# A change to a kernel

A Trainium2 kernel in raw Bass. Each change is traced through the code before it is run; then its result is given, and at the end why.

## The inputs

From the reference program:

~~~python
kernel_name = 'mk_hybrid_d1_jaxref_r4_e774d6'
~~~

The reference program's inputs, by name, type and shape:

~~~text
L0_attn_a_x: float32 [8, 2048, 256]
L0_attn_a_in_proj_w: float32 [512, 256]
L0_attn_a_sel_proj_w: float32 [2072, 256]
L0_attn_a_out_proj_w: float32 [256, 512]
L0_attn_a_A_log: float32 [8]
L0_attn_a_dt_bias: float32 [8]
L0_attn_a_rms_weight: float32 [512]
L0_attn_b_in_w: float32 [256, 768]
L0_attn_b_in_b: float32 [768]
L0_attn_b_short_w: float32 [768, 3]
L0_attn_b_short_b: float32 [768]
L0_attn_b_mlp_w1: float32 [3, 64]
L0_attn_b_mlp_b1: float32 [64]
L0_attn_b_mlp_w2: float32 [64, 64]
L0_attn_b_mlp_b2: float32 [64]
L0_attn_b_mlp_w3: float32 [64, 64]
L0_attn_b_mlp_b3: float32 [64]
L0_attn_b_mlp_wo: float32 [64, 256]
L0_attn_b_freq: float32 [1, 64]
L0_attn_b_filt_bias: float32 [256]
L0_attn_b_out_w: float32 [256, 256]
L0_attn_b_out_b: float32 [256]
L0_ffn_W_r: float32 [256, 256]
L0_ffn_W_k: float32 [256, 256]
L0_ffn_W_v: float32 [256, 256]
L0_ffn_mu_r: float32 [256]
L0_ffn_mu_k: float32 [256]
~~~

## The kernel

This version passes the check below. Parts that the changes do not touch are left out, as marked.

~~~python
import numpy as np
import concourse.bass as bass
from concourse import mybir
from contextlib import ExitStack
F32 = mybir.dt.float32
BF16 = mybir.dt.bfloat16
F32R = mybir.dt.float32r
ALU = mybir.AluOpType
ACT = mybir.ActivationFunctionType
BATCH, SEQ, DIM = 8, 2048, 256
HEADS, HEAD_U, STATE = 8, 64, 128
TOK = 128
CHUNKS = SEQ // TOK
TILES = BATCH * CHUNKS
COLS = TILES * HEADS
KT = DIM // 128
# ... lines 17 to 19 left out
LN_EPS, RMS_EPS = 1e-5, 1e-6
# ... lines 21 to 27 left out
def wait(eng, sem, value):
    if isinstance(value, int) and value <= 0:
        return
    eng.wait_ge(sem, value)
def over(ap, n):
    return ap.unsqueeze(len(ap.shape)).broadcast_to(list(ap.shape) + [n])
def normalise_tokens(nc, ctx, t):
    sb = lambda name, shape, dt=F32: ctx.enter_context(nc.sbuf_tensor(name, shape, dt))
    ps = lambda name, shape, dt=F32: ctx.enter_context(nc.psum_tensor(name, shape, dt))
    sem = lambda name: ctx.enter_context(nc.semaphore(name))
    w_scal = sb("w_scal", [128, KT, 24])
    xg = sb("xg", [128, 2, 4, DIM])
    xn = sb("xn_g", [128, 4, DIM])
    stats = sb("stats_g", [128, 4, 6])
    mean_var = sb("mean_var_g", [128, 4, 2])
    var_eps = sb("var_eps_g", [128, 4])
    rstd = sb("rstd_g", [128, 4])
    xt = sb("xt_g", [128, 4, KT, TOK])
    p_tr = [ps(f"p_tr{k}", [128, 4 * TOK]) for k in range(KT)]
# ... lines 47 to 53 left out
    with nc.Block() as block:
        @block.sync
        def _(sp):
            sp.dma_start(w_scal[:, :, :], t["w_scal"].rearrange("(k p) n -> p k n", p=128)).then_inc(w_in, 16)
            def load(g, par):
                wait(sp, xn_ready, 2 * g + par - 1)
                sp.dma_start(xg[:, par, :, :], t["x"][bass.ds((2 * g + par) * 4 * TOK, 4 * TOK), :]
                             .rearrange("(q p) c -> p q c", p=128)).then_inc(x_in[par], 16)
# ... lines 62 to 67 left out
        def _(pool):
# ... lines 69 to 95 left out
                g_.tensor_tensor(rstd[:, :], var_eps[:, :], t["minus_half"][:, 0:4], ALU.pow).then_inc(rstd_ready, 1)
# ... lines 97 to 100 left out
        def _(dve):
# ... lines 102 to 126 left out
        def _(pe):
# ... lines 128 to 151 left out
        def _(act):
# ... lines 153 to 169 left out
def scan_parameters(nc, ctx, t):
    sb = lambda name, shape, dt=F32: ctx.enter_context(nc.sbuf_tensor(name, shape, dt))
    sem = lambda name: ctx.enter_context(nc.semaphore(name))
# ... lines 173 to 183 left out
    with nc.Block() as block:
        @block.sync
        def _(sp):
# ... lines 187 to 192 left out
        def _(dve):
# ... lines 194 to 269 left out
        def _(act):
            s_ = nc.scalar
# ... lines 272 to 288 left out
        def _(pe):
# ... lines 290 to 302 left out
                nc.tensor.matmul(pp[1][:, c], t["after"][:, :], arr["a"][:, c], start=True, stop=True)
                last = nc.tensor.matmul(pp[3][:, c], t["ones"][:, :], arr["a"][:, c], start=True, stop=True)
            last.then_inc(pe_done, 1)
def long_filter(nc, ctx, t):
    sb = lambda name, shape, dt=F32: ctx.enter_context(nc.sbuf_tensor(name, shape, dt))
    sem = lambda name: ctx.enter_context(nc.semaphore(name))
# ... lines 309 to 317 left out
    with nc.Block() as block:
        @block.sync
        def _(sp):
# ... lines 321 to 329 left out
        def _(pe):
# ... lines 331 to 348 left out
        def _(dve):
# ... lines 350 to 374 left out
        def _(act):
# ... lines 376 to 378 left out
def mixer_and_first_ffn(nc, ctx, t):
    sb = lambda name, shape, dt=F32: ctx.enter_context(nc.sbuf_tensor(name, shape, dt))
    W4 = GROUP * STATE
    H64 = GROUP * HEAD_U
    ident, ident_b, upto, after, mask = t["ident"], t["ident_b"], t["upto"], t["after"], t["mask"]
# ... lines 384 to 388 left out
    w_r, w_k, w_v, mu = t["w_r_sb"], t["w_k_sb"], t["w_v_sb"], t["mu_sb"]
    stage = sb("stage", [128, KT, 2560])
    keep = sb("keep", [128, TILES + 1])
# ... lines 392 to 407 left out
    xn = [sb(f"xn_{n}", [128, DIM]) for n in "12"]
    stats, mean_var, var_eps, rstd = ([sb(f"{what}_{n}", [128, w]) for n in "12"] for what, w in
                                      (("stats", 6), ("mean_var", 2), ("var_eps", 1), ("rstd", 1)))
    xT = sb("xT", [128, KT, TOK + 1])
    dx, x_r, x_k = sb("dx", [128, KT, TOK]), sb("x_r", [128, KT, TOK]), sb("x_k", [128, KT, TOK])
    tanh_r, k_pos, k_sq, gated = sb("tanh_r", [128, DIM]), sb("k_pos", [128, 256]), sb("k_sq", [128, KT, TOK]), sb("gated", [128, DIM])
# ... lines 414 to 417 left out
    bank = [ctx.enter_context(nc.psum_tensor(f"bank{k}", [128, 512], F32)) for k in range(8)]
    p_bc, p_tr, p_arg, p_gram, p_y, p_post = bank[0:2], bank[2:4], bank[4], bank[5], bank[6], bank[7]
# ... lines 420 to 427 left out
    def wait_for(eng, step, i):
        each = 16 if step.startswith(("load", "store")) else 1
        wait(eng, s[step], min(i + 1, TILES) * each if isinstance(i, int) else (i + 1) * each)
# ... lines 431 to 434 left out
    def bank_read(eng, bank, step, i):
        at = [name for name, _, _ in bank].index(step)
        lag = bank[at][1]
        if isinstance(i, int):
            for n, (name, other, reader) in enumerate(bank):
                if name != step:
                    wait_for(eng, reader, i + lag - other - (1 if n > at else 0))
        else:
            _, other, reader = bank[at - 1]
            wait_for(eng, reader, i + (lag - other - (0 if at else 1)))
# ... lines 445 to 452 left out
    LAGS = 4
    def rounds(eng, body):
        def some(it):
            def on(lag, step, *args):
                if 0 <= it - lag < TILES:
                    step(it - lag, *args)
            return on
        for it in range(LAGS + 1):
            body(some(it))
        with eng.Fori(LAGS + 1, TILES) as it:
            body(lambda lag, step, *args: step(it - lag if lag else it, *args))
        for it in range(TILES, TILES + LAGS):
            body(some(it))
    with nc.Block() as block:
        @block.sync
        def _(sp):
            by_k = lambda name: t[name].rearrange("(k p) n -> p k n", p=128)
            for dst, src in ((stage[:, :, 0:2048], by_k("w_bc")), (stage[:, :, 2048:2560], by_k("w_u")), (w_out[:, :, :], by_k("w_out")),
                             (rms_w[:, :], t["rms_w"]), (in_b[:, :], t["in_b"]), (short[:, :, :], t["short"]), (mu[:, :, :], t["mu"]),
                             (in_w[:, :, :], by_k("in_w")), (w_r[:, :, :], by_k("w_r")), (w_k[:, :, :], by_k("w_k")), (w_v[:, :, :], by_k("w_v"))):
                sp.dma_start(dst, src).then_inc(s["weights_in"], 16)
            at = lambda n: n if isinstance(n, int) else sp.snap(n)
# ... lines 475 to 478 left out
            def load_xnT(i):
                block_at, this = at(i * (TOK * DIM)), at(i * 1)
                wait(sp, s["split_rest"], this)
                sp.dma_start(xnT_raw[:, :, :], flat["xnT_dram"][bass.ds(block_at, TOK * DIM)]
                             .rearrange("(p k n) -> p k n", p=128, k=KT)).then_inc(s["load_xnT"], 16)
            def load_early(i):
                early_at, this = at(i * P_ALL), at(i * 1)
                for user in ("turn_b0", "turn_c0", "turn_b1", "turn_c1", "steps0", "steps1"):
                    wait(sp, s[user], this)
                sp.dma_start(early[:, :], flat["params_dram"][:, bass.ds(early_at, P_EARLY)]).then_inc(s["load_early"], 16)
            def load_late(i):
                late_at, this = at(i * P_ALL + P_EARLY), at(i * 1)
                wait(sp, s["carry_state"], this)
                wait(sp, s["take_y1"], this)
                sp.dma_start(late[:, :], flat["params_dram"][:, bass.ds(late_at, P_ALL - P_EARLY)]).then_inc(s["load_late"], 16)
            def load_x(j):
                block_at, this = at(j * (TOK * DIM)), at(j * 1)
                wait(sp, s["residual1"], this)
                sp.dma_start(x_in[:, :], flat["x"][bass.ds(block_at, TOK * DIM)].rearrange("(p c) -> p c", p=TOK)).then_inc(s["load_x"], 16)
            def store_x2(j):
                block_at, nxt = at(j * (TOK * DIM)), at(j + 1)
                wait(sp, s["residual2"], nxt)
                sp.dma_start(flat["x2_dram"][bass.ds(block_at, TOK * DIM)].rearrange("(p c) -> p c", p=TOK), x2[:, :]).then_inc(s["store_x2"], 16)
            def store_conv(j):
                tok_at, nxt = at(j * TOK), at(j + 1)
                wait(sp, s["short_filter"], nxt)
                sp.dma_start(flat["x0T_dram"][:, :, bass.ds(tok_at, TOK)], conv[:, 0:KT, :]).then_inc(s["store_x0"], 16)
                sp.dma_start(flat["vxT_dram"][:, :, bass.ds(tok_at, TOK)], vx[:, :, :]).then_inc(s["store_vx"], 16)
            def body(on):
                on(0, load_xnT)
                on(1, load_late)
                on(0, load_early)
                on(4, store_conv)
                on(2, load_x)
                on(3, store_x2)
            rounds(sp, body)
            for step in ("store_x2", "store_x0", "store_vx"):
                wait_for(sp, step, TILES - 1)
        @block.tensor
        def _(pe):
            mm, tp = nc.tensor.matmul, nc.tensor.transpose
# ... lines 520 to 599 left out
            def xn_over(j):
                wait_for(pe, "norm1", j)
                bank_read(pe, BANK_7, "xn_over", j)
                for k in range(KT):
                    last = tp(p_post[:, k * TOK:(k + 1) * TOK], xn[0][:, k * 128:(k + 1) * 128], ident[:, :])
                last.then_inc(s["xn_over"], 1)
            def receptance_key(j):
                wait_for(pe, "shift_mix", j)
                bank_read(pe, BANK_7, "receptance_key", j)
                for e in range(KT):
                    for k in range(KT):
                        mm(p_post[:, DIM + e * TOK:DIM + (e + 1) * TOK], w_k[:, k, e * 128:(e + 1) * 128], x_k[:, k, :],
                           start=(k == 0), stop=(k == KT - 1))
                for k in range(KT):
                    last = mm(p_post[:, 0:DIM], x_r[:, k, :], w_r[:, k, :], start=(k == 0), stop=(k == KT - 1))
                last.then_inc(s["receptance_key"], 1)
            def value(j):
                wait_for(pe, "r_and_k", j)
                bank_read(pe, BANK_7, "value", j)
                for k in range(KT):
                    last = mm(p_post[:, 0:DIM], k_sq[:, k, :], w_v[:, k, :], start=(k == 0), stop=(k == KT - 1))
                last.then_inc(s["value"], 1)
            def body(on):
                on(0, project_bc, 0, 1)
                on(0, project_bc, 0, 0)
                on(4, widen, 1)
                on(1, gram, 0)
                on(1, turn_over, 1, 1)
                on(1, turn_over, 1, 0)
                on(3, xn_over)
                on(0, project_bc, 1, 1)
                on(0, decay_logs, 0)
                on(1, gram, 1)
                on(3, receptance_key)
                on(1, outputs, 0)
                on(2, y_over)
                on(0, project_bc, 1, 0)
                on(3, value)
                on(1, new_state)
                on(0, turn_over, 0, 1)
                on(2, project_out)
                on(1, outputs, 1)
                on(0, turn_over, 0, 0)
                on(3, x2n_over)
                on(0, project_u)
                on(3, widen, 0)
                on(0, decay_logs, 1)
            rounds(pe, body)
        @block.scalar
        def _(act):
            s_ = nc.scalar
            def split_xnT(i):
# ... lines 652 to 654 left out
                s_.copy(xnT[0][:, :, :], xnT_raw[:, :, :]).then_inc(s["split_hi"], 1)
            def exponentials(i, g):
                wait_for(act, f"logs{g}", i)
                wait_for(act, f"mix{g}", i - 1)
                s_.activation(decay[g][:, :], p_arg[:, :], ACT.Exp).then_inc(s[f"exp{g}"], 1)
            def copy_turned(i, g, c):
# ... lines 661 to 664 left out
                s_.copy(turned_t[g][c][:, :], p_tr[c][:, :]).then_inc(s[f"copy_{BC[c]}{g}"], 1)
# ... lines 666 to 670 left out
            def copy_yT(j):
                wait_for(act, "y_over", j)
                wait_for(act, "project_out", j - 1)
                s_.copy(yT[:, :], p_post[:, :]).then_inc(s["copy_yT"], 1)
            def copy_x2T(j):
                wait_for(act, "x2n_over", j)
                wait_for(act, "widen1", j - 1)
                s_.copy(x2T[:, :, :], halves(p_post[:, 0:DIM])).then_inc(s["copy_x2T"], 1)
# ... lines 679 to 688 left out
            def copy_xT(j):
                wait_for(act, "xn_over", j)
                s_.copy(xT[:, :, 1:TOK + 1], halves(p_post[:, 0:DIM])).then_inc(s["copy_xT"], 1)
            def r_and_k(j):
                wait_for(act, "receptance_key", j)
                wait_for(act, "value", j - 1)
                wait_for(act, "residual2", j - 1)
                s_.activation(k_pos[:, :], p_post[:, DIM:512], ACT.Relu)
                act.drain()
                s_.activation(k_sq[:, :, :], halves(k_pos[:, :]), ACT.Square)
                s_.activation(tanh_r[:, :], p_post[:, 0:DIM], ACT.Tanh, scale=0.5).then_inc(s["r_and_k"], 1)
# ... lines 700 to 703 left out
            def body(on):
                on(0, split_xnT)
                on(4, take_up, 0)
                on(4, take_up, 1)
                on(1, exponentials, 1)
                on(3, copy_xT)
                on(1, copy_turned, 1, 0)
                on(1, copy_turned, 1, 1)
                on(2, square_y)
                on(3, r_and_k)
                on(0, exponentials, 0)
                on(2, copy_yT)
                on(0, copy_turned, 0, 1)
                on(3, copy_x2T)
                on(0, copy_turned, 0, 0)
            rounds(act, body)
        @block.gpsimd
        def _(pool):
# ... lines 722 to 741 left out
            def split_xnT(i):
                wait_for(pool, "split_hi", i)
                g_.tensor_tensor(xnT[1][:, :, :], xnT_raw[:, :, :], xnT[0][:, :, :].bitcast(F32), ALU.subtract).then_inc(s["split_rest"], 1)
# ... lines 745 to 751 left out
            def add_turned(i, g, c):
# ... lines 753 to 756 left out
                g_.tensor_tensor(turned[g][c][:, :], rot1[c][:, :], rot2[c][:, :], ALU.add).then_inc(s[f"turn_{BC[c]}{g}"], 1)
# ... lines 758 to 761 left out
            def add_own(i, g):
                pool.drain()
                wait_for(pool, f"exp{g}", i)
                g_.tensor_tensor(decay[g][:, :], decay[g][:, :], own[g][:, :], ALU.add).then_inc(s[f"own{g}"], 1)
# ... lines 766 to 772 left out
            def scan_rstd(j):
# ... lines 774 to 777 left out
                g_.tensor_tensor(y_rstd[:, :], ms_eps[:, :], t["minus_half"][:, 0:1], ALU.pow).then_inc(s["scan_rstd"], 1)
            def layer_rstd(j, n):
                wait_for(pool, f"residual{n}", j)
                g_.tensor_tensor(rstd[n - 1][:, :], var_eps[n - 1][:, :], t["minus_half"][:, 0:1], ALU.pow).then_inc(s[f"rstd{n}"], 1)
            def body(on):
                on(0, split_xnT)
                on(1, own_diagonal, 0)
                on(1, add_own, 0)
                on(0, masked_steps, 0)
                on(1, own_diagonal, 1)
                on(0, add_turned, 0, 1)
                on(1, decay_values)
                on(2, scan_rstd)
                on(0, masked_steps, 1)
                on(1, add_own, 1)
                on(3, layer_rstd, 2)
                on(0, add_turned, 0, 0)
                on(0, add_turned, 1, 1)
                on(1, fade_state)
                on(2, layer_rstd, 1)
                on(0, add_turned, 1, 0)
            rounds(pool, body)
        @block.vector
        def _(dve):
# ... lines 802 to 823 left out
            def take_y(i, g):
# ... lines 825 to 830 left out
                v_.tensor_tensor(y[:, g * H64:(g + 1) * H64], p_y[:, 0:H64], y_from[g][:, :], ALU.add).then_inc(s[f"take_y{g}"], 1)
            def carry_state(i):
                wait_for(dve, "fade", i)
                wait_for(dve, "new_state", i)
                v_.tensor_tensor(state[:, :], p_state[:, :], state[:, :], ALU.add).then_inc(s["carry_state"], 1)
            def norm(src, n):
# ... lines 837 to 840 left out
                v_.tensor_scalar(var_eps[n - 1][:, :], mean_var[n - 1][:, 1:2], LN_EPS, None, ALU.add).then_inc(s[f"residual{n}"], 1)
            def normalised(j, src, n):
                wait_for(dve, f"rstd{n}", j)
                wait_for(dve, "xn_over" if n == 1 else "x2n_over", j - 1)
                v_.tensor_scalar(xn[n - 1][:, :], src, mean_var[n - 1][:, 0:1], rstd[n - 1][:, :],
                                 ALU.subtract, ALU.mult).then_inc(s[f"norm{n}"], 1)
# ... lines 847 to 855 left out
            def shift_mix(j):
                wait_for(dve, "copy_xT", j)
                wait_for(dve, "receptance_key", j - 1)
                v_.tensor_tensor(dx[:, :, :], xT[:, :, 1:TOK + 1], xT[:, :, 0:TOK], ALU.subtract)
                dve.drain()
                for k in range(KT):
                    for which, dst in enumerate((x_r, x_k)):
                        last = v_.scalar_tensor_tensor(out=dst[:, k, :], in0=dx[:, k, :], scalar=mu[:, which, k:k + 1],
                                                       in1=xT[:, k, 0:TOK], op0=ALU.mult, op1=ALU.add)
                last.then_inc(s["shift_mix"], 1)
            def residual2(j):
                wait_for(dve, "value", j)
                wait_for(dve, "r_and_k", j)
# ... lines 869 to 884 left out
            def carry_up(j):
                v_.tensor_scalar(up[:, :, 0:2], up[:, :, TOK:TOK + 2], keep[:, bass.ds(j, 1)], None, ALU.mult).then_inc(s["carry_up"], 1)
            dve.wait_ge(s["weights_in"], 16 * 11)
            dve.wait_ge(s["setup"], 1)
            def body(on):
                on(1, gate_values)
                on(0, rotate, 0, 1)
                on(0, rotate, 0, 0)
                on(1, weigh_gram, 0)
                on(3, shift_mix)
                on(4, short_filter)
                on(1, take_y, 0)
                on(0, rotate, 1, 1)
                on(3, residual2)
                on(1, weigh_gram, 1)
                on(3, carry_up)
                on(3, lambda j: normalised(j, x2[:, :], 2))
                on(2, residual1)
                on(0, rotate, 1, 0)
                on(1, carry_state)
                on(1, take_y, 1)
                on(2, lambda j: normalised(j, x1[:, :], 1))
            rounds(dve, body)
def long_convolution(nc, ctx, t):
    sb = lambda name, shape, dt=F32: ctx.enter_context(nc.sbuf_tensor(name, shape, dt))
    sem = lambda name: ctx.enter_context(nc.semaphore(name))
    U, Q, SLOTS = 4, 4, 8
    ident = t["ident"]
# ... lines 913 to 921 left out
    yv = [sb(f"yv{p}", [128, U, TOK]) for p in range(Q)]
    pst = lambda name: ctx.enter_context(nc.psum_tensor(name, [128, 512], F32))
    p_sig, p_y, p_back = [pst(f"p_sig{p}") for p in range(2)], [pst(f"p_yc{p}") for p in range(2)], [pst(f"p_back{p}") for p in range(2)]
    skip_in = sem("skip_in")
    toep_in = [sem(f"toep_in{u}") for u in range(SLOTS)]
    quad_in, yv_out = [sem(f"quad_in{p}") for p in range(Q)], [sem(f"yv_out{p}") for p in range(Q)]
    sig_over, sig_ready, conv_ready, ys_ready, back_ready, yv_ready = (
        sem("sig_over"), sem("sig_ready"), sem("conv_ready"), sem("ys_ready"), sem("back_ready"), sem("yv_ready"))
    upper_by = {eng: sem(f"upper_by_{eng}") for eng in PARTS}
    def copy_upper(eng, name, copy, it, place):
        slot, (a, b) = place % SLOTS, PARTS[name]
        eng.wait_ge(toep_in[slot], 16 * (Q * U // SLOTS * it + place // SLOTS) + 16)
        copy(toep[slot][HALF:, a:b], toep[slot][0:HALF, a + HALF:b + HALF]).then_inc(upper_by[name], 1)
# ... lines 935 to 938 left out
    with nc.Block() as block:
        @block.sync
        def _(sp):
            at = lambda n: n if isinstance(n, int) else sp.snap(n)
            sp.dma_start(skip[:, :], t["filt_bias"].partition_broadcast(128)).then_inc(skip_in, 16)
            def quad(it, q):
# ... lines 945 to 947 left out
                for u in range(U):
                    wait(sp, conv_ready, frees[u])
# ... lines 950 to 959 left out
        def _(act):
            at = lambda n: n if isinstance(n, int) else act.snap(n)
            flat = {n: t[n].rearrange("c t n -> (c t n)") for n in ("vxT_dram", "x0T_dram", "yT_dram")}
            QUAD = U * TILES * TOK
            rows = lambda name, off: flat[name][bass.ds(off, QUAD)].rearrange("(u t n) -> t u n", u=U, t=TILES)
            def fetch(off, q, frees):
                wait(act, yv_ready, frees)
                act.dma_start(vt[q][:, :, :], rows("vxT_dram", off)).then_inc(quad_in[q], 16)
                act.dma_start(x0t[q][:, :, :], rows("x0T_dram", off)).then_inc(quad_in[q], 16)
            def store(off, q, done):
                wait(act, yv_ready, done)
                act.dma_start(rows("yT_dram", off), yv[q][:, :, :]).then_inc(yv_out[q], 16)
            def copy_signal(n, p):
                act.wait_ge(sig_over, n + 1)
                wait(act, conv_ready, n - 1)
                nc.scalar.copy(sig[p][:, :], p_sig[p][:, 0:TILES]).then_inc(sig_ready, 1)
            def copy_sums(n, p):
                wait(act, conv_ready, n + 1)
                wait(act, back_ready, n - 1)
                nc.scalar.copy(ys[p][:, :], p_y[p][:, 0:TILES]).then_inc(ys_ready, 1)
            def body(it, first=False, last=False):
                for q in range(Q):
                    for u in range(U):
                        n = Q * U * it + U * q + u
                        copy_signal(n, u % 2)
                        place = U * q + u + AHEAD
                        if not (last and place >= Q * U):
                            copy_upper(act, "act", nc.scalar.copy, it, place)
                        if not (first and q == 0 and u == 0):
                            copy_sums(n - 1, (u - 1) % 2)
                        if u == 2 and not (first and q == 0):
                            off, off_next, done = at((Q * it + q - 1) * QUAD), at((Q * it + q + Q - 1) * QUAD), at((Q * it + q) * U)
                            slot = (q - 1) % Q
                            store(off, slot, done)
                            if not (last and q > 0):
                                fetch(off_next, slot, done)
            for q in range(Q):
                fetch(q * QUAD, q, 0)
            for place in range(AHEAD):
                copy_upper(act, "act", nc.scalar.copy, 0, place)
            body(0, first=True)
            with act.Fori(1, ITERS - 1) as it:
                body(it)
            body(ITERS - 1, last=True)
            copy_sums(DIM - 1, 1)
            store((Q * ITERS - 1) * QUAD, Q - 1, DIM)
# ... lines 1006 to 1008 left out
        def _(pe):
            mm, tp = nc.tensor.matmul, nc.tensor.transpose
            def signal_over(it, q, u):
# ... lines 1012 to 1014 left out
                wait(pe, sig_ready, n - 1)
                tp(p_sig[u % 2][:, 0:TILES], vt[q][:, u, :], ident[:, :]).then_inc(sig_over, 1)
            def convolve(it, q, u):
# ... lines 1018 to 1021 left out
                wait(pe, ys_ready, n - 1)
                p = u % 2
                for lag in range(CHUNKS):
                    last = mm(by_seq(p_y[p][:, 0:TILES])[:, :, lag:], toep[(U * q + u) % SLOTS][:, lag * TOK:(lag + 1) * TOK],
                              by_seq(sig[p][:, :])[:, :, 0:CHUNKS - lag], start=(lag == 0), stop=(lag == CHUNKS - 1))
                last.then_inc(conv_ready, 1)
            def back_over(it, q, u):
                n = Q * U * it + U * q + u
                pe.wait_ge(ys_ready, n + 1)
                wait(pe, yv_ready, n - 1)
                tp(p_back[u % 2][:, 0:TOK], ys[u % 2][:, :], ident[:, :]).then_inc(back_ready, 1)
            def body(it, first=False):
                for q in range(Q):
                    for u in range(U):
                        nxt = (it, q, u + 1) if u + 1 < U else (it, q + 1, 0) if q + 1 < Q else (it + 1, 0, 0)
                        prev = (it, q, u - 1) if u else (it, q - 1, U - 1) if q else (it - 1, Q - 1, U - 1)
                        if not (first == "last" and q == Q - 1 and u == U - 1):
                            signal_over(*nxt)
                        convolve(it, q, u)
                        if not (first is True and q == 0 and u == 0):
                            back_over(*prev)
            signal_over(0, 0, 0)
            body(0, first=True)
            with pe.Fori(1, ITERS - 1) as it:
                body(it)
            body(ITERS - 1, first="last")
            back_over(ITERS - 1, Q - 1, U - 1)
        @block.vector
        def _(dve):
            v_ = nc.vector
            def skip_and_gate(it, q, u):
                n = Q * U * it + U * q + u
                channel = at_n(n)
                if u == 0:
                    dve.wait_ge(quad_in[q], 32 * it + 32)
                    wait(dve, yv_out[q], 16 * it)
                dve.wait_ge(back_ready, n + 1)
                v_.scalar_tensor_tensor(out=skipped[u % 2][:, :], in0=vt[q][:, u, ::-1], scalar=skip[:, bass.ds(channel, 1)],
                                        in1=p_back[u % 2][:, 0:TOK], op0=ALU.mult, op1=ALU.add)
                dve.drain()
                v_.tensor_tensor(yv[q][:, u, :], skipped[u % 2][:, :], x0t[q][:, u, :], ALU.mult).then_inc(yv_ready, 1)
            at_n = lambda n: n if isinstance(n, int) else dve.snap(n)
            dve.wait_ge(skip_in, 16)
            def body(it, last=False):
                for q in range(Q):
                    for u in range(U):
                        place = U * q + u + AHEAD
                        if not (last and place >= Q * U):
                            copy_upper(dve, "dve", nc.vector.tensor_copy, it, place)
                        skip_and_gate(it, q, u)
            for place in range(AHEAD):
                copy_upper(dve, "dve", nc.vector.tensor_copy, 0, place)
            body(0)
            with dve.Fori(1, ITERS - 1) as it:
                body(it)
# ... lines 1077 to 1112 stand in the diff
            at = lambda n: n if isinstance(n, int) else sp.snap(n)
            yflat, xflat, oflat = (t["yT_dram"].rearrange("(k p) t n -> p k (t n)", p=128), t["x2_dram"].rearrange("r c -> (r c)"),
# ... lines 1115 to 1254 stand in the diff
        for n in ("ident", "upto", "after", "ones", "nxt", "wrap"):
            t[n] = const(n)
        t["mask"], t["ident_b"] = const("mask", BF16), const("ident_b", BF16)
        t["minus_half"] = ctx.enter_context(nc.sbuf_tensor("minus_half", [128, 4], F32))
        t["xnT_dram"] = nc.dram_tensor("xnT_dram", (TILES, 128, KT, TOK), F32, kind="Internal").ap()
        t["params_dram"] = nc.dram_tensor("params_dram", (128, TILES, P_ALL), F32, kind="Internal").ap()
        t["taps_dram"] = nc.dram_tensor("taps_dram", (DIM, TOK - 1 + SEQ), F32, kind="Internal").ap()
        with ExitStack() as early:
            t["scal"] = early.enter_context(nc.sbuf_tensor("scal", [128, TILES, 24], F32))
            with ExitStack() as c:
                normalise_tokens(nc, c, t)
            with ExitStack() as c:
                scan_parameters(nc, c, t)
        with ExitStack() as c:
            long_filter(nc, c, t)
        t["x2_dram"] = nc.dram_tensor("x2_dram", (TILES * TOK, DIM), F32, kind="Internal").ap()
        for n in ("x0T_dram", "vxT_dram", "yT_dram"):
            t[n] = nc.dram_tensor(n, (DIM, TILES, TOK), F32, kind="Internal").ap()
        keepers = lambda name, shape: ctx.enter_context(nc.sbuf_tensor(name, shape, F32))
        for n in ("w_r", "w_k", "w_v"):
            t[n + "_sb"] = keepers(n + "_sb", [128, KT, DIM])
        t["mu_sb"] = keepers("mu_sb", [128, 2, KT])
        with ExitStack() as c:
            mixer_and_first_ffn(nc, c, t)
        with ExitStack() as c:
            long_convolution(nc, c, t)
        with ExitStack() as c:
            project_and_second_ffn(nc, c, t)
_OWN = ("x", "w_scal", "dt_bias", "A_log", "pos", "mlp_w1", "mlp_w2", "mlp_w3", "mlp_wo", "freq_b", "decay",
        "w_u", "w_bc", "w_out", "rms_w", "w_r", "w_k", "w_v", "mu", "in_w", "in_b", "short", "filt_bias", "out_w", "out_b")
def kernel(**inputs):
    import numpy as _np
    import concourse.bacc as _bacc
    from concourse import mybir as _mybir
    from concourse.bass_utils import run_bass_kernel_spmd as _run
    nc = _bacc.Bacc("TRN2", target_bir_lowering=False, num_devices=1)
    a = {k.replace("L0_", "").replace("attn_", ""): _np.asarray(v) for k, v in inputs.items()}
# ... lines 1292 to 1299 left out
    arrays = {
        "x": a["a_x"].reshape(TILES * TOK, DIM),
# ... lines 1302 to 1309 left out
        "w_r": a["ffn_W_r"].T, "w_k": a["ffn_W_k"].T, "w_v": a["ffn_W_v"].T,
        "mu": _np.stack([a["ffn_mu_r"].reshape(KT, 128).T, a["ffn_mu_k"].reshape(KT, 128).T], axis=1),
        "in_w": a["b_in_w"], "in_b": a["b_in_b"].reshape(-1, 128).T,
        "short": _np.concatenate([a["b_short_w"].reshape(6, 128, 3), a["b_short_b"].reshape(6, 128, 1)], axis=2).transpose(1, 0, 2),
        "filt_bias": a["b_filt_bias"], "out_w": a["b_out_w"], "out_b": a["b_out_b"],
    }
    arrays = {n: _np.ascontiguousarray(arrays[n]) for n in _OWN}
    t = {n: nc.dram_tensor("arg_" + n, v.shape, _mybir.dt.from_np(v.dtype), kind="ExternalInput").ap() for n, v in arrays.items()}
    t["out"] = nc.dram_tensor("out", (TILES * TOK, DIM), F32, kind="ExternalOutput").ap()
    build(nc, t)
    r = _run(nc, [{"arg_" + n: v for n, v in arrays.items()}], core_ids=[0])
    return r.results[0]["out"].reshape(BATCH, SEQ, DIM)
~~~

## The check

Each version is built for the chip and then run in the instruction-level simulator with its race detector on. The run must end, and the outputs must be finite and agree with the reference within bounds. A version can fail by a data race, a semaphore race, a deadlock, NaN or inf, wrong values, a read of memory that it has not written, or a refusal by the build. The simulator fills memory that was never written with NaN and refuses most reads of bytes that still belong to an earlier tile.

## Change 1, to the kernel above

~~~diff
--- before.py
+++ after.py
@@ -1077,36 +1077,44 @@
             body(ITERS - 1, last=True)
 def project_and_second_ffn(nc, ctx, t):
     sb = lambda name, shape, dt=F32: ctx.enter_context(nc.sbuf_tensor(name, shape, dt))
-    names = ("weights2_in proj_ready x3_ready rstd3_ready var3_ready xn3_ready xn3T_ready xT3_done mixed3 rk3_ready tanh_done "
-             "k3_done v3_ready y_ready3 setup3 x2b_ready").split()
+    two = lambda name, shape: [sb(f"{name}_{p}", shape) for p in range(2)]
+    names = ("weights2_in setup2 bias2 project2 add2 rstd2nd norm2nd xn2nd_over copy2nd_xT first_column difference mix2nd "
+             "receptance_key2 r_and_k2 value2 output2").split()
     s = {n: ctx.enter_context(nc.semaphore(n)) for n in names}
-    R = 4
-    load_in = [ctx.enter_context(nc.semaphore(f"load{u}")) for u in range(R)]
-    stored = [ctx.enter_context(nc.semaphore(f"stored{u}")) for u in range(R)]
+    R, SLOTS = 8, 4
+    load_in = [ctx.enter_context(nc.semaphore(f"load{u}")) for u in range(SLOTS)]
+    stored = [ctx.enter_context(nc.semaphore(f"stored{u}")) for u in range(SLOTS)]
     ident = t["ident"]
     w_r, w_k, w_v, mu = t["w_r_sb"], t["w_k_sb"], t["w_v_sb"], t["mu_sb"]
     out_w, out_b = sb("out_w", [128, KT, DIM]), sb("out_b", [128, DIM])
-    keep = sb("keep3", [128, TILES + 1])
-    yv = [sb(f"yvT{u}", [128, KT, TOK]) for u in range(R)]
+    keep = sb("keep3", [128, TILES])
+    yv = [sb(f"yvT{u}", [128, KT, TOK]) for u in range(SLOTS)]
     x3 = [sb(f"x3_{u}", [128, DIM]) for u in range(R)]
-    mean_var = [sb(f"mean_var3_{u}", [128, 2]) for u in range(R)]
-    stats, var_eps, rstd = sb("stats3", [128, 6]), [sb(f"var_eps3_{p}", [128, 1]) for p in range(2)], [sb(f"rstd3_{p}", [128, 1]) for p in range(2)]
-    xn = sb("xn3", [128, DIM])
-    xT = sb("xT3", [128, KT, TOK + 1])
-    dx = sb("dx3", [128, KT, TOK])
-    x_r, x_k = [sb(f"x_r3_{p}", [128, KT, TOK]) for p in range(2)], [sb(f"x_k3_{p}", [128, KT, TOK]) for p in range(2)]
-    tanh, k_pos, k_sq = [sb(f"tanh3_{p}", [128, DIM]) for p in range(2)], sb("k_pos3", [128, 256]), [sb(f"k_sq3_{p}", [128, KT, TOK]) for p in range(2)]
-    gated = sb("gated3", [128, DIM])
+    out = [sb(f"out3_{u}", [128, DIM]) for u in range(SLOTS)]
+    stats, mean_var, var_eps, rstd = sb("stats3", [128, 6]), two("mean_var3", [128, 2]), two("var_eps3", [128, 1]), two("rstd3", [128, 1])
+    xn, xT, dx = two("xn3", [128, DIM]), two("xT3", [128, KT, TOK + 1]), two("dx3", [128, KT, TOK])
+    x_r, x_k, tanh_r, k_sq = two("x_r3", [128, KT, TOK]), two("x_k3", [128, KT, TOK]), two("tanh3", [128, DIM]), two("k_sq3", [128, KT, TOK])
+    k_pos, gated = two("k_pos3", [128, 256]), two("gated3", [128, DIM])
     bank = [ctx.enter_context(nc.psum_tensor(f"bank3_{k}", [128, 512], F32)) for k in range(8)]
     p_proj, p_tr, p_rk, p_v = bank[0:2], bank[2:4], bank[4:6], bank[6:8]
-    def rounds(eng, body, stages):
-        for i in range(R):
-            body(i, i, range(min(i, 3) + 1))
+    def wait_for(eng, step, i):
+        wait(eng, s[step], i + 1)
+    def in_slot(sem, each, g, v, back=0):
+        return sem[v % SLOTS], each * (R // SLOTS * g + (v - back) // SLOTS + 1)
+    LAGS = 6
+    def rounds(eng, body):
+        def some(g, u):
+            def on(lag, step):
+                if 0 <= R * g + u - lag < TILES:
+                    step(g, u - lag)
+            return on
+        for u in range(R):
+            body(some(0, u))
         with eng.Fori(1, TILES // R) as g:
             for u in range(R):
-                body(g * R + u, u, range(4))
-        for i in range(TILES, TILES + 3):
-            body(i, i % R, range(i - TILES + 1, 4))
+                body(lambda lag, step: step(g, u - lag))
+        for u in range(LAGS):
+            body(some(TILES // R, u))
     with nc.Block() as block:
         @block.sync
         def _(sp):
@@ -1115,140 +1123,169 @@
                                    t["out"].rearrange("r c -> (r c)"))
             sp.dma_start(out_w[:, :, :], t["out_w"].rearrange("(k p) n -> p k n", p=128)).then_inc(s["weights2_in"], 16)
             sp.dma_start(out_b[:, :], t["out_b"].partition_broadcast(128)).then_inc(s["weights2_in"], 16)
-            def body(i, u, stages):
-                if 0 in stages:
-                    tok_at, block_at, free_y, free_x = at(i * TOK), at(i * (TOK * DIM)), at(i - R + 1), at((i - u) * (16 // R))
-                    wait(sp, s["proj_ready"], free_y)
-                    sp.dma_start(yv[u][:, :, :], yflat[:, :, bass.ds(tok_at, TOK)]).then_inc(load_in[u], 16)
-                    wait(sp, stored[u], free_x)
-                    sp.dma_start(x3[u][:, :], xflat[bass.ds(block_at, TOK * DIM)].rearrange("(p c) -> p c", p=TOK)).then_inc(load_in[u], 16)
-            rounds(sp, body, 4)
+            def load(g, v):
+                i = R * g + v
+                tok_at, block_at, slot_free = at(i * TOK), at(i * (TOK * DIM)), at(i - SLOTS + 1)
+                wait(sp, s["project2"], slot_free)
+                wait(sp, s["bias2"], slot_free)
+                sp.dma_start(yv[v % SLOTS][:, :, :], yflat[:, :, bass.ds(tok_at, TOK)]).then_inc(load_in[v % SLOTS], 16)
+                sp.dma_start(x3[v % R][:, :], xflat[bass.ds(block_at, TOK * DIM)].rearrange("(p c) -> p c", p=TOK)).then_inc(load_in[v % SLOTS], 16)
+            def store(g, v):
+                i = R * g + v
+                block_at, done = at(i * (TOK * DIM)), at(i + 1)
+                wait(sp, s["output2"], done)
+                sp.dma_start(oflat[bass.ds(block_at, TOK * DIM)].rearrange("(p c) -> p c", p=TOK), out[v % SLOTS][:, :]).then_inc(stored[v % SLOTS], 16)
+            def body(on):
+                on(0, load)
+                on(6, store)
+            rounds(sp, body)
+            for u in range(SLOTS):
+                sp.wait_ge(stored[u], 16 * TILES // SLOTS)
         @block.gpsimd
         def _(pool):
             g_ = nc.gpsimd
-            g_.memset(xT[:, :, :], 0.0)
+            g_.memset(xT[0][:, :, :], 0.0)
+            g_.memset(xT[1][:, :, :], 0.0)
             g_.memset(keep[:, :], 1.0)
             pool.drain()
-            g_.memset(keep[:, 0:TILES].rearrange("p (b c) -> p b c", b=BATCH)[:, :, 0], 0.0)
-            pool.drain().then_inc(s["setup3"], 1)
+            g_.memset(keep[:, :].rearrange("p (b c) -> p b c", b=BATCH)[:, :, 0], 0.0)
+            pool.drain().then_inc(s["setup2"], 1)
             pool.wait_ge(s["weights2_in"], 32)
-            def body(i, u, stages):
-                if 0 in stages:
-                    pool.wait_ge(load_in[u], (i - u) * (32 // R) + 32)
-                    g_.tensor_tensor(x3[u][:, :], x3[u][:, :], out_b[:, :], ALU.add).then_inc(s["x2b_ready"], 1)
-                    pool.wait_ge(s["var3_ready"], i + 1)
-                    wait(pool, s["xn3_ready"], i - 1)
-                    g_.tensor_tensor(rstd[u % 2][:, :], var_eps[u % 2][:, :], t["minus_half"][:, 0:1], ALU.pow).then_inc(s["rstd3_ready"], 1)
-            rounds(pool, body, 4)
+            def add_bias(g, v):
+                wait(pool, *in_slot(load_in, 32, g, v))
+                g_.tensor_tensor(x3[v % R][:, :], x3[v % R][:, :], out_b[:, :], ALU.add).then_inc(s["bias2"], 1)
+            def layer_rstd(g, v):
+                i, p = R * g + v, v % 2
+                wait_for(pool, "add2", i)
+                wait_for(pool, "norm2nd", i - 2)
+                g_.tensor_tensor(rstd[p][:, :], var_eps[p][:, :], t["minus_half"][:, 0:1], ALU.pow).then_inc(s["rstd2nd"], 1)
+            def first_column(g, v):
+                i, p = R * g + v, v % 2
+                wait_for(pool, "copy2nd_xT", i - 1)
+                wait_for(pool, "mix2nd", i - 2)
+                before = keep[:, bass.ds(i, 1)].broadcast_to([128, KT])
+                g_.tensor_tensor(xT[p][:, :, 0], xT[1 - p][:, :, TOK], before, ALU.mult).then_inc(s["first_column"], 1)
+            def difference(g, v):
+                i, p = R * g + v, v % 2
+                pool.drain()
+                wait_for(pool, "copy2nd_xT", i)
+                wait_for(pool, "mix2nd", i - 2)
+                g_.tensor_tensor(dx[p][:, :, :], xT[p][:, :, 1:TOK + 1], xT[p][:, :, 0:TOK], ALU.subtract).then_inc(s["difference"], 1)
+            def body(on):
+                on(0, add_bias)
+                on(2, difference)
+                on(0, layer_rstd)
+                on(1, first_column)
+            rounds(pool, body)
         @block.scalar
         def _(act):
             s_ = nc.scalar
-            at = lambda n: n if isinstance(n, int) else act.snap(n)
-            oflat = t["out"].rearrange("r c -> (r c)")
-            def body(i, u, stages):
-                if 1 in stages:
-                    j = i - 1
-                    act.wait_ge(s["xn3T_ready"], j + 1)
-                    wait(act, s["mixed3"], j)
-                    s_.copy(xT[:, :, 1:TOK + 1], p_tr[(u - 1) % 2][:, 0:DIM].rearrange("p (k n) -> p k n", k=KT)).then_inc(s["xT3_done"], 1)
-                if 2 in stages:
-                    j, p = i - 2, u % 2
-                    act.wait_ge(s["rk3_ready"], j + 1)
-                    wait(act, s["v3_ready"], j - 1)
-                    s_.activation(k_pos[:, :], p_rk[p][:, DIM:512], ACT.Relu)
-                    act.drain()
-                    s_.activation(k_sq[p][:, :, :], k_pos[:, :].rearrange("p (k n) -> p k n", k=KT), ACT.Square).then_inc(s["k3_done"], 1)
-                    wait(act, s["y_ready3"], j - 1)
-                    s_.activation(tanh[p][:, :], p_rk[p][:, 0:DIM], ACT.Tanh, scale=0.5).then_inc(s["tanh_done"], 1)
-                if 3 in stages:
-                    j = i - 3
-                    block_at, done = at(j * (TOK * DIM)), at(j + 1)
-                    act.wait_ge(s["y_ready3"], done)
-                    act.dma_start(oflat[bass.ds(block_at, TOK * DIM)].rearrange("(p c) -> p c", p=TOK), x3[(u - 3) % R][:, :]).then_inc(stored[(u - 3) % R], 16)
-            rounds(act, body, 4)
-            for u in range(R):
-                act.wait_ge(stored[u], 16 * TILES // R)
+            def copy_xT(g, v):
+                i, p = R * g + v, v % 2
+                wait_for(act, "xn2nd_over", i)
+                wait_for(act, "mix2nd", i - 2)
+                wait_for(act, "difference", i - 2)
+                wait_for(act, "first_column", i - 1)
+                s_.copy(xT[p][:, :, 1:TOK + 1], p_tr[p][:, 0:DIM].rearrange("p (k n) -> p k n", k=KT)).then_inc(s["copy2nd_xT"], 1)
+            def r_and_k(g, v):
+                i, p = R * g + v, v % 2
+                wait_for(act, "receptance_key2", i)
+                wait_for(act, "value2", i - 2)
+                wait_for(act, "output2", i - 2)
+                s_.activation(k_pos[p][:, :], p_rk[p][:, DIM:512], ACT.Relu)
+                act.drain()
+                s_.activation(k_sq[p][:, :, :], k_pos[p][:, :].rearrange("p (k n) -> p k n", k=KT), ACT.Square)
+                s_.activation(tanh_r[p][:, :], p_rk[p][:, 0:DIM], ACT.Tanh, scale=0.5).then_inc(s["r_and_k2"], 1)
+            def body(on):
+                on(3, r_and_k)
+                on(1, copy_xT)
+            rounds(act, body)
         @block.tensor
         def _(pe):
             mm, tp = nc.tensor.matmul, nc.tensor.transpose
             pe.wait_ge(s["weights2_in"], 32)
-            def body(i, u, stages):
-                if 1 in stages:
-                    j, p = i - 1, (u - 1) % 2
-                    pe.wait_ge(s["xn3_ready"], j + 1)
-                    wait(pe, s["xT3_done"], j - 1)
+            def project(g, v):
+                i, p = R * g + v, v % 2
+                wait(pe, *in_slot(load_in, 32, g, v))
+                wait_for(pe, "add2", i - 2)
+                for k in range(KT):
+                    last = mm(p_proj[p][:, 0:DIM], yv[v % SLOTS][:, k, :], out_w[:, k, :], start=(k == 0), stop=(k == KT - 1))
+                last.then_inc(s["project2"], 1)
+            def xn_over(g, v):
+                i, p = R * g + v, v % 2
+                wait_for(pe, "norm2nd", i)
+                wait_for(pe, "copy2nd_xT", i - 2)
+                for k in range(KT):
+                    last = tp(p_tr[p][:, k * TOK:(k + 1) * TOK], xn[p][:, k * 128:(k + 1) * 128], ident[:, :])
+                last.then_inc(s["xn2nd_over"], 1)
+            def receptance_key(g, v):
+                i, p = R * g + v, v % 2
+                wait_for(pe, "mix2nd", i)
+                wait_for(pe, "r_and_k2", i - 2)
+                for e in range(KT):
                     for k in range(KT):
-                        last = tp(p_tr[p][:, k * TOK:(k + 1) * TOK], xn[:, k * 128:(k + 1) * 128], ident[:, :])
-                    last.then_inc(s["xn3T_ready"], 1)
-                if 3 in stages:
-                    j, p = i - 3, (u - 3) % 2
-                    pe.wait_ge(s["k3_done"], j + 1)
-                    wait(pe, s["y_ready3"], j - 1)
-                    for k in range(KT):
-                        last = mm(p_v[p][:, 0:DIM], k_sq[p][:, k, :], w_v[:, k, :], start=(k == 0), stop=(k == KT - 1))
-                    last.then_inc(s["v3_ready"], 1)
-                if 2 in stages:
-                    j, p = i - 2, u % 2
-                    pe.wait_ge(s["mixed3"], j + 1)
-                    wait(pe, s["tanh_done"], j - 1)
-                    for e in range(KT):
-                        for k in range(KT):
-                            mm(p_rk[p][:, DIM + e * TOK:DIM + (e + 1) * TOK], w_k[:, k, e * 128:(e + 1) * 128], x_k[p][:, k, :],
-                               start=(k == 0), stop=(k == KT - 1))
-                    for k in range(KT):
-                        last = mm(p_rk[p][:, 0:DIM], x_r[p][:, k, :], w_r[:, k, :], start=(k == 0), stop=(k == KT - 1))
-                    last.then_inc(s["rk3_ready"], 1)
-                if 0 in stages:
-                    pe.wait_ge(load_in[u], (i - u) * (32 // R) + 32)
-                    wait(pe, s["x3_ready"], i - 1)
-                    for k in range(KT):
-                        last = mm(p_proj[u % 2][:, 0:DIM], yv[u][:, k, :], out_w[:, k, :], start=(k == 0), stop=(k == KT - 1))
-                    last.then_inc(s["proj_ready"], 1)
-            rounds(pe, body, 4)
+                        mm(p_rk[p][:, DIM + e * TOK:DIM + (e + 1) * TOK], w_k[:, k, e * 128:(e + 1) * 128], x_k[p][:, k, :],
+                           start=(k == 0), stop=(k == KT - 1))
+                for k in range(KT):
+                    last = mm(p_rk[p][:, 0:DIM], x_r[p][:, k, :], w_r[:, k, :], start=(k == 0), stop=(k == KT - 1))
+                last.then_inc(s["receptance_key2"], 1)
+            def value(g, v):
+                i, p = R * g + v, v % 2
+                wait_for(pe, "r_and_k2", i)
+                wait_for(pe, "output2", i - 2)
+                for k in range(KT):
+                    last = mm(p_v[p][:, 0:DIM], k_sq[p][:, k, :], w_v[:, k, :], start=(k == 0), stop=(k == KT - 1))
+                last.then_inc(s["value2"], 1)
+            def body(on):
+                on(0, project)
+                on(3, receptance_key)
+                on(4, value)
+                on(1, xn_over)
+            rounds(pe, body)
         @block.vector
         def _(dve):
             v_ = nc.vector
-            dve.wait_ge(s["setup3"], 1)
-            def body(i, u, stages):
-                if 1 in stages:
-                    j, q = i - 1, (u - 1) % R
-                    wait(dve, s["xn3T_ready"], j)
-                    dve.wait_ge(s["rstd3_ready"], j + 1)
-                    v_.tensor_scalar(xn[:, :], x3[q][:, :], mean_var[q][:, 0:1], rstd[q % 2][:, :], ALU.subtract, ALU.mult).then_inc(s["xn3_ready"], 1)
-                if 3 in stages:
-                    j, q = i - 3, (u - 3) % R
-                    dve.wait_ge(s["v3_ready"], j + 1)
-                    dve.wait_ge(s["tanh_done"], j + 1)
-                    if 0 not in stages:
-                        dve.drain()
-                    v_.scalar_tensor_tensor(out=gated[:, :], in0=tanh[q % 2][:, :], scalar=1.0, in1=p_v[q % 2][:, 0:DIM], op0=ALU.add, op1=ALU.mult)
-                if 0 in stages:
-                    dve.wait_ge(s["proj_ready"], i + 1)
-                    dve.wait_ge(s["x2b_ready"], i + 1)
-                    v_.tensor_tensor(x3[u][:, :], p_proj[u % 2][:, 0:DIM], x3[u][:, :], ALU.add).then_inc(s["x3_ready"], 1)
-                dve.drain()
-                if 3 in stages:
-                    j, q = i - 3, (u - 3) % R
-                    v_.scalar_tensor_tensor(out=x3[q][:, :], in0=gated[:, :], scalar=0.5, in1=x3[q][:, :], op0=ALU.mult, op1=ALU.add).then_inc(s["y_ready3"], 1)
-                if 0 in stages:
-                    v_.bn_stats(stats[:, :], x3[u][:, :])
-                    dve.drain()
-                    v_.bn_aggr(mean_var[u][:, :], stats[:, :])
-                    dve.drain()
-                    v_.tensor_scalar(var_eps[u % 2][:, :], mean_var[u][:, 1:2], LN_EPS, None, ALU.add).then_inc(s["var3_ready"], 1)
-                if 1 in stages:
-                    j, q = i - 1, (u - 1) % R
-                    dve.wait_ge(s["xT3_done"], j + 1)
-                    wait(dve, s["rk3_ready"], j - 1)
-                    v_.tensor_tensor(dx[:, :, :], xT[:, :, 1:TOK + 1], xT[:, :, 0:TOK], ALU.subtract)
-                    dve.drain()
-                    for k in range(KT):
-                        for which, dst in enumerate((x_r[q % 2], x_k[q % 2])):
-                            v_.scalar_tensor_tensor(out=dst[:, k, :], in0=dx[:, k, :], scalar=mu[:, which, k:k + 1],
-                                                    in1=xT[:, k, 0:TOK], op0=ALU.mult, op1=ALU.add)
-                    dve.drain()
-                    v_.tensor_scalar(xT[:, :, 0], xT[:, :, TOK], keep[:, bass.ds(i, 1)], None, ALU.mult).then_inc(s["mixed3"], 1)
-            rounds(dve, body, 4)
+            dve.wait_ge(s["setup2"], 1)
+            def add_and_stats(g, v):
+                i, p = R * g + v, v % 2
+                wait_for(dve, "project2", i)
+                wait_for(dve, "bias2", i)
+                v_.tensor_tensor(x3[v % R][:, :], p_proj[p][:, 0:DIM], x3[v % R][:, :], ALU.add)
+                dve.drain()
+                v_.bn_stats(stats[:, :], x3[v % R][:, :])
+                dve.drain()
+                v_.bn_aggr(mean_var[p][:, :], stats[:, :])
+                dve.drain()
+                wait_for(dve, "rstd2nd", i - 2)
+                v_.tensor_scalar(var_eps[p][:, :], mean_var[p][:, 1:2], LN_EPS, None, ALU.add).then_inc(s["add2"], 1)
+            def normalise(g, v):
+                i, p = R * g + v, v % 2
+                wait_for(dve, "rstd2nd", i)
+                wait_for(dve, "xn2nd_over", i - 2)
+                v_.tensor_scalar(xn[p][:, :], x3[v % R][:, :], mean_var[p][:, 0:1], rstd[p][:, :], ALU.subtract, ALU.mult).then_inc(s["norm2nd"], 1)
+            def shift_mix(g, v):
+                i, p = R * g + v, v % 2
+                wait_for(dve, "difference", i)
+                wait_for(dve, "receptance_key2", i - 2)
+                for k in range(KT):
+                    for which, dst in enumerate((x_r[p], x_k[p])):
+                        last = v_.scalar_tensor_tensor(out=dst[:, k, :], in0=dx[p][:, k, :], scalar=mu[:, which, k:k + 1],
+                                                       in1=xT[p][:, k, 0:TOK], op0=ALU.mult, op1=ALU.add)
+                last.then_inc(s["mix2nd"], 1)
+            def output(g, v):
+                i, p = R * g + v, v % 2
+                wait_for(dve, "value2", i)
+                wait_for(dve, "r_and_k2", i)
+                v_.scalar_tensor_tensor(out=gated[p][:, :], in0=tanh_r[p][:, :], scalar=1.0, in1=p_v[p][:, 0:DIM], op0=ALU.add, op1=ALU.mult)
+                dve.drain()
+                wait(dve, *in_slot(stored, 16, g, v, SLOTS))
+                v_.scalar_tensor_tensor(out=out[v % SLOTS][:, :], in0=gated[p][:, :], scalar=0.5, in1=x3[v % R][:, :], op0=ALU.mult, op1=ALU.add).then_inc(s["output2"], 1)
+            def body(on):
+                on(0, add_and_stats)
+                on(2, shift_mix)
+                on(4, output)
+                on(0, normalise)
+            rounds(dve, body)
 def build(nc, t):
     with ExitStack() as ctx:
         const = lambda name, dt=F32: ctx.enter_context(nc.sbuf_tensor(name, [128, 128], dt))
~~~

### Trace

1. Hunks.
- Hunk 1: new semaphore names; `R, SLOTS = 8, 4`; `x3` gets 8 slots, `yv` and the new `out` get 4; `xn, xT, dx, mean_var, k_pos, gated` are doubled, `stats` stays single; `keep` is `TILES` wide. New `wait_for`, `in_slot`, and `rounds` with `LAGS = 6`, calling `step(g, u - lag)`. The PSUM banks are unchanged.
- Hunk 2, SP: `load` at lag 0, `store` at lag 6 (moved from ACT), final waits on `stored`.
- Pool: `add_bias` 0, `difference` 2, `layer_rstd` 0, `first_column` 1.
- ACT: `r_and_k` 3, `copy_xT` 1.
- PE: `project` 0, `receptance_key` 3, `value` 4, `xn_over` 1.
- DVE: `add_and_stats` 0, `shift_mix` 2, `output` 4, `normalise` 0.

2. Counts. TILES = 128, so the rounds are 0..7, then g = 1..15, then 128..133, where lag 6 reaches tile 127. For `load_in` with g=1, v=-0=0, tile 8: slot 0, 32·(2+0+1) = 96, the third load of slot 0 (tiles 0, 4, 8). For `stored` in `output` with g=1, v=-4, tile 4: slot 0, 16·(2+(-8)//4+1) = 16, store 0. Tile 0 gives 0 and is skipped. Tile 127 (g=16, v=-1): slot 3, 16·(32-2+1) = 496, the 31st store of slot 3, tile 123. The final wait is 16·128//4 = 512. The counts agree.

3. Can one slot's semaphore mix two tiles? Load i waits `project2` and `bias2` ≥ i-3, so both waiters on load i-4 have passed. Store i waits `output2` ≥ i+1, and output i waited for store i-4 in full. Both are closed.

4. Deadlock, round r. SP: load r needs project r-4; store r-6 needs output r-6 (DVE round r-2). Pool: `difference(r-2)` needs copy r-2 (ACT round r-1). `layer_rstd(r)` needs `add_and_stats(r)`, which needs project r and bias r, both first in their rounds. `first_column(r-1)` needs copy r-2 and mix r-3, both from round r-1. DVE: mix r-2 follows difference r-2; output r-4 needs value r-4 (PE round r, after rk r-3, which needs mix r-3 from round r-1) and store r-8 (SP round r-2). `normalise(r)` needs rstd r. ACT: `r_and_k(r-3)` needs rk r-3 and output r-5; copy r-1 needs `xn_over(r-1)`, which needs norm r-1, and first_column r-2. No cycle forms.

5. Is `x3[i % 8]` overwritten by load i while tile i-8 is still read? The last reader is output i-8. In SP round i-1, store i-7 waits `output2` ≥ i-6, which covers output i-8 before load i is issued. For i = 8, round 7 runs store 1 with `output2` ≥ 2. `normalise(i-8)` is covered by bias i-4 and Pool's `first_column` chain through copy and `xn_over`. The store now reads `out`, guarded in step 2.

6. `xT`. `first_column(i)` writes `xT[p][:, :, 0]` and reads `xT[1-p][:, :, TOK]` after `copy2nd_xT` i-1. The earlier readers of column 0 are mix i-2, waited directly, and difference i-2, which mix i-2 waited on. Copy i+1 overwrites `xT[1-p]` after `wait_for(act, "first_column", i - 1)`, which is first_column i. `difference(i)` reads column 0 after `pool.drain()`, one round after first_column i; mix i inherits that through `difference`. For tile 0, `xT[1]` and `keep` were memset and drained. `keep[:, ds(i, 1)]` is zero at i = 0, 16, ..., matching the old index j+1 applied to the next tile. The operands are fp32 SBUF, [128, 2], legal on Pool; `broadcast_to` on a register-offset slice is builder behaviour that the printed lines do not settle.

7. PSUM. `p_proj[p]`: project i waits `add2` i-2, fired after drains behind the read. `p_tr[p]`: waits copy i-2. `p_rk[p]`: waits `r_and_k2` i-2, on the last Tanh, with a drain after the Relu. In `receptance_key` the groups run in sequence, so each `start=True` clears only finished groups' bits. `p_v[p]`: waits output i-2. No bank is shared by two engines unordered.

8. ACT buffers. `k_sq[p]` waits value i-2; `tanh_r[p]` waits output i-2. `k_pos[p]`: Relu i writes after Square i-2 read it, with the drain of tile i-1 between. `r_and_k2` rides on Tanh while `value` reads Square's `k_sq`; the Trainium skill, PSUM page, states that the ScalarE queue is strict FIFO, and the same reliance covers `x_r`/`x_k` under `last` on DVE.

9. DVE neighbours, since the old trailing drains are gone.
- `gated[p]`: the write in output i follows the read in output i-2 with drains between. Closed.
- `stats`: drains on both sides of `bn_aggr`.
- `x3` in `normalise(i)`: written before three drains.
- `mean_var[p]`: `bn_aggr(i)` writes it; `normalise(i-2)` read it in round i-2, and the drains of rounds i-1 and i lie between. `normalise(i)` reads it after the drain behind `bn_aggr`.
- `var_eps[p]`: waits `rstd2nd` i-2; Pool's `rstd[p]` waits `norm2nd` i-2.
- `xn[p]` waits `xn2nd_over` i-2; `x_r/x_k[p]` wait `receptance_key2` i-2; `dx[p]` waits mix i-2.
- `normalise(r-1)` followed by the `x3[r]` add touches different slots.

10. Pool neighbours. `add_bias(i)` writes `x3` in place after `load_in` and after `weights2_in` ≥ 32 for `out_b`; DVE reads it after `bias2`. `first_column(r-1)` is followed by `add_bias(r+1)` on other bytes, then the drain. The Trainium skill, GPSIMD page, warns about reads across Q7 cores; all these operands keep their partitions.

11. Registers and loop arithmetic. SP's `load` now snaps 3 values and `store` 2, over 8 unrolled tiles: 40 snaps a trip, against 4·4 = 16 before. The passing `long_convolution` ACT body snaps 3·4 = 12. Pool adds 8 register-offset slices of `keep`, and every engine has many distinct wait expressions `8g + c`. Negative constants such as `R * g + v` with v = -6 give tile 2 at g = 1, so offsets stay in range; waits there are ≥ 0 (output tile 4, i-2+1 = 3). How many registers a sequencer has, and whether a snap is freed after use, the Trainium skill does not say. Each snap is used directly by the wait or DMA beside it.

12. Values. `out = 0.5·gated + x3` with `x3 = proj + x2 + out_b` is the old formula. The semaphore count is 16+8 against 16+8. SBUF growth is about a dozen 1 KiB tiles per partition.

13. Weighing. No printed line gives a certain fault: every reused buffer has a wait or drain, the counts match at tiles 0, 4, 8 and 127, and no cycle exists. The open risks sit in the builder, namely 40 snaps in SP's loop and the broadcast register slice on Pool. The riskiest new access is load i overwriting `x3[i % 8]`, closed by `wait(sp, s["output2"], done)` in the previous round's store. The forecast is a pass.

Verdict before the run: it passes the check (chance of passing: 66 in 100).

### Result

The version passed the check.

## Why change 1 passed

A near version failed with a data race:

~~~text
RaceCondition: Single-core race (core 0)
WRITE(gated3) without proper synchronization with prior op READ(gated3) which is DVE instruction #8702, but this WRITE is only synchronized with DVE instructions through #8701.
Prior Instruction I-7367 : DVE TensorScalarPtr wait:S[stored3]>=R[DVE_tmp_7283] out=[dt.float32@out3_3_set:[[256, 128], [1, 256]]] in=[dt.float32@gated3_set:[[256, 128], [1, 256]], 0.5, dt.float32@x3_3_set:[[256, 128], [1, 256]]] op0=AluOpType.mult reverse0=False op1=AluOpType.add reverse1=False apply_transpose=False is_tensor_scalar_addr=False is_scalar_tensor_tensor=True is_tensor_tensor_scan=False negate_second_output=False  update:S[output2]++1
[cut]
~~~

From that version to this one:

~~~diff
--- before.py
+++ after.py
@@ -1095,5 +1095,5 @@
     xn, xT, dx = two("xn3", [128, DIM]), two("xT3", [128, KT, TOK + 1]), two("dx3", [128, KT, TOK])
     x_r, x_k, tanh_r, k_sq = two("x_r3", [128, KT, TOK]), two("x_k3", [128, KT, TOK]), two("tanh3", [128, DIM]), two("k_sq3", [128, KT, TOK])
-    k_pos, gated = two("k_pos3", [128, 256]), sb("gated3", [128, DIM])
+    k_pos, gated = two("k_pos3", [128, 256]), two("gated3", [128, DIM])
     bank = [ctx.enter_context(nc.psum_tensor(f"bank3_{k}", [128, 512], F32)) for k in range(8)]
     p_proj, p_tr, p_rk, p_v = bank[0:2], bank[2:4], bank[4:6], bank[6:8]
@@ -1277,8 +1277,8 @@
                 wait_for(dve, "value2", i)
                 wait_for(dve, "r_and_k2", i)
-                v_.scalar_tensor_tensor(out=gated[:, :], in0=tanh_r[p][:, :], scalar=1.0, in1=p_v[p][:, 0:DIM], op0=ALU.add, op1=ALU.mult)
+                v_.scalar_tensor_tensor(out=gated[p][:, :], in0=tanh_r[p][:, :], scalar=1.0, in1=p_v[p][:, 0:DIM], op0=ALU.add, op1=ALU.mult)
                 dve.drain()
                 wait(dve, *in_slot(stored, 16, g, v, SLOTS))
-                v_.scalar_tensor_tensor(out=out[v % SLOTS][:, :], in0=gated[:, :], scalar=0.5, in1=x3[v % R][:, :], op0=ALU.mult, op1=ALU.add).then_inc(s["output2"], 1)
+                v_.scalar_tensor_tensor(out=out[v % SLOTS][:, :], in0=gated[p][:, :], scalar=0.5, in1=x3[v % R][:, :], op0=ALU.mult, op1=ALU.add).then_inc(s["output2"], 1)
             def body(on):
                 on(0, add_and_stats)
~~~

The tightest place is `gated` in `output`: the first `scalar_tensor_tensor` writes it and the second reads it. The message states the rule: a VectorE write must be synchronized with an earlier VectorE read of the same bytes, and program order does not count. The Trainium skill, "VectorE: DVE Perf Modes", measures only read-after-write on one engine, so the write-after-read hazard is not shown for the chip.

With one `gated3`, the drains in `add_and_stats` separate the read of tile i-1 from the write of tile i in rounds up to 127. The tail rounds have no lag-0 step. I-7367 names `out3_3` and `x3_3` with a register wait on `stored3`, which fits only tile 123 (123 % 4 = 3, 123 % 8 = 3) in the last loop trip: every earlier tile with these slots is followed by a round that has the drains. The write is then tile 124 in round 128, whose waits reach `output2` only through tile 122.

`two("gated3", [128, DIM])` with `gated[p]` moves the previous reader to tile i-2. The `dve.drain()` inside output i-1 then lies between. Also, `value` waits `wait_for(pe, "output2", i - 2)` before raising `value2`. The original kernel's single `gated` was protected in the tail by `if 0 not in stages: dve.drain()`.

The trace in hindsight. The forecast was right. Step 9 decided it, pairing the `gated[p]` write with the read in output i-2 across a drain. It did not run tail rounds 128 to 133, where `add_and_stats` is absent and the second buffer matters; step 13 ranked `x3` as riskiest instead.

Step 1 is false on one name: "`mean_var` ... doubled". It went from 4 copies (`range(R)`, R = 4) to 2. Step 11 misnames its example: `output` has no wait on tile i-2; the count 3 for tile 4 is the wait of `value` on `output2`.

The result settles the builder doubts of steps 6 and 11: the 40 snaps in SP's loop and `broadcast_to` on the register slice of `keep` build and run. Step 8's reliance on queue order for `k_sq` and `x_r`/`x_k` passed the simulator; on the chip it is not run.

To carry over. When a lagged pipeline is rewritten and a scratch buffer on one engine is reused from tile to tile, check the tail rounds separately: a drain that belongs to a lag-0 step is gone there, so the write needs a drain or a wait before it, or a second buffer with a drain or a wait that still lies between the read and the next write of the same buffer.
